# A change to a kernel

A Trainium2 kernel in raw Bass. Each change is traced through the code before it is run; then its result is given, and at the end why.

## The inputs

From the reference program:

~~~python
kernel_name = 'mk_sandwich_d2_jaxref_r4_773f9b'
~~~

The reference program's inputs, by name, type and shape:

~~~text
L0_attn_hidden_states: float32 [4, 512, 512]
L0_attn_in_proj_w: float32 [1024, 512]
L0_attn_gate_proj_w: float32 [1024, 512]
L0_attn_out_proj_w: float32 [512, 1024]
L0_attn_conv_weight: float32 [1024, 4]
L0_attn_conv_bias: float32 [1024]
L0_attn_dt_w: float32 [16, 64]
L0_attn_dt_b: float32 [16]
L0_attn_A_log: float32 [16, 64]
L0_attn_B: float32 [16, 64]
L0_attn_C: float32 [16, 64]
L0_attn_D: float32 [16, 64]
L0_ffn_gate_weight: float32 [8, 512]
L0_ffn_gate_up_weights: float32 [8, 704, 512]
L0_ffn_down_weights: float32 [8, 512, 352]
L0_ffn_shared_gate_up: float32 [1408, 512]
L0_ffn_shared_down: float32 [512, 704]
L1_attn_Wq: float32 [512, 2048]
L1_attn_Wk: float32 [512, 2048]
L1_attn_Wv: float32 [512, 2048]
L1_attn_Wa: float32 [512, 16]
L1_attn_ba: float32 [16]
L1_attn_Wb: float32 [512, 16]
L1_attn_bb: float32 [16]
L1_attn_Wg: float32 [512, 2048]
L1_attn_Wo: float32 [2048, 512]
L1_attn_qcw: float32 [2048, 4]
L1_attn_qcb: float32 [2048]
L1_attn_kcw: float32 [2048, 4]
L1_attn_kcb: float32 [2048]
L1_attn_vcw: float32 [2048, 4]
L1_attn_vcb: float32 [2048]
L1_attn_ln_w: float32 [128]
L1_attn_ln_b: float32 [128]
L1_ffn_switch_w: float32 [8, 262144]
L1_ffn_switch_b: float32 [8]
L1_ffn_w1: float32 [8, 32, 32]
L1_ffn_b1: float32 [8, 32]
L1_ffn_w2: float32 [8, 32, 32]
L1_ffn_b2: float32 [8, 32]
L1_ffn_w3: float32 [512, 512]
L1_ffn_b3: float32 [512]
~~~

## The kernel

This version passes the check below. Parts that the changes do not touch are left out, as marked.

~~~python
from contextlib import ExitStack
import concourse.bass as bass
from concourse import mybir
from concourse.alu_op_type import AluOpType as ALU
ACT = mybir.ActivationFunctionType
AX = mybir.AxisListType
F32 = mybir.dt.float32
U32 = mybir.dt.uint32
I32 = mybir.dt.int32
P = 128
DM = 512
KD = DM // P
NB = 4
SEQ = 512
# ... lines 15 to 18 left out
CT = INNER // P
TAPS = 4
NE = 8
FE = 352
FT = [(0, 128), (128, 128), (256, 96)]
NSH = 2
NX = NE + NSH
# ... lines 26 to 36 left out
GATED = len(FT) - 1
UNGATED = [f for f in range(NSH * len(FT)) if f != GATED]
KEPT = [NB - 2, NB - 1]
AHEAD = 5
class Program:
    def __init__(self, nc, io):
        self.nc, self.io = nc, io
        self.lasting = ExitStack()
# ... lines 45 to 49 left out
    def swdge_sem(self, name):
        return self.lasting.enter_context(self.nc.semaphore(name))
# ... lines 52 to 59 left out
    def sb(self, stack, name, shape, dt=F32):
        return stack.enter_context(self.nc.sbuf_tensor(name, shape, dt))
    def ps(self, stack, name, shape, dt=F32):
        return stack.enter_context(self.nc.psum_tensor(name, shape, dt))
def stand(e, passed):
    e.sem_inc(passed, 1)
# ... lines 66 to 74 left out
def rstd_vector(e, ve, t, g, var, step, n):
# ... lines 76 to 80 left out
    for i in range(3):
        e.wait_ge(step, n + 4 * i + 3)
        e.tensor_tensor(t, g, g, ALU.mult).then_inc(step, 1)
        e.wait_ge(step, n + 4 * i + 4)
        e.tensor_tensor(t, t, ve, ALU.mult).then_inc(step, 1)
        e.wait_ge(step, n + 4 * i + 5)
# ... lines 87 to 93 stand in the diff
    T1 = TAPS - 1
    RS = 15
    with ExitStack() as st:
        sb = lambda n, s: pr.sb(st, "a_" + n, s)
        ps = lambda n, s: pr.ps(st, "a_ps_" + n, s)
# ... lines 99 to 113 left out
        drive = sb("drive", [P, 2, SEQ])
        skip = sb("skip", [P, 2, SEQ])
        state = sb("state", [P, 2, SEQ])
        y = sb("y", [P, TPB, DM])
# ... lines 118 to 126 stand in the diff
        first_loaded, second_loaded, out_loaded = sem("first_weights_loaded"), sem("second_weights_loaded"), sem("out_weights_loaded")
        cols_loaded, shared_loaded = sem("columns_loaded"), sem("shared_loaded")
        head_mask, dt_made, exp_made, neg_made = sem("head_mask"), sem("dt_made"), sem("exp_made"), sem("neg_made")
        pj_ready, gt_ready, dt_ready, yo_ready = sem("pj_ready"), sem("gt_ready"), sem("dt_ready"), sem("yo_ready")
        tap_done = sem("tap_done")
        conv_step = sem("conv_step")
        gt_free = sem("gt_free")
        silu_done = sem("silu_done")
        soft_step = sem("soft_step")
        pos_done = sem("pos_done")
# ... lines 137 to 152 left out
        def _(e):
# ... lines 154 to 163 left out
            e.dma_start(s_gu0[:, :, 0:2 * FE], io["w_gu"][NE]).then_inc(shared_loaded, 16)
            e.dma_start(s_gu0[:, :, 2 * FE:2 * FE + NE], io["gate_w"]).then_inc(shared_loaded, 16)
# ... lines 166 to 176 left out
            e.wait_ge(shared_loaded, 16 * 2)
        @block.gpsimd
        def _(e):
# ... lines 180 to 196 left out
            for m in range(NB * CT):
                c = m % CT
                e.wait_ge(silu_done, m + 1)
# ... lines 200 to 203 left out
        def _(e):
            def turn_tile(i, c):
                j = i * TPB + c
                e.wait_ge(x_normed, j + 1)
                if j > 0:
                    e.wait_ge(xt_done, j)
                for k in range(KD):
                    mm = e.transpose(turned[:, k, :], yn[:, c, k * P:(k + 1) * P], con["ident"][:, :])
                mm.then_inc(turn_ready, 1)
            def turn(i):
                for c in range(TPB):
                    turn_tile(i, c)
            def project_in(m):
                b, c = m // CT, m % CT
                if m >= 2:
                    e.wait_ge(conv_step, (m - 1) * T1)
                for k in range(KD):
                    mm = e.matmul(pj[c % 2][:, :], w_in[:, k, c * P:(c + 1) * P], XT[:, b, k, :],
                                  start=(k == 0), stop=(k == KD - 1))
                mm.then_inc(pj_ready, 1)
            def project_gate(m):
# ... lines 225 to 227 left out
                for k in range(KD):
                    mm = e.matmul(gt[:, :], w_gate[:, k, c * P:(c + 1) * P], XT[:, b, k, :],
                                  start=(k == 0), stop=(k == KD - 1))
                mm.then_inc(gt_ready, 1)
            def step_size(m):
                c = m % CT
                e.wait_ge(silu_done, m + 1)
                if m >= 2:
                    e.wait_ge(pos_done, m - 1)
                e.matmul(dtp[c % 2][:, :], dt_mat[:, c, :], xc[:, c, :], start=True, stop=True).then_inc(dt_ready, 1)
            def out(b, t, lo, hi):
                if lo == 0 and b * TPB + t >= 2:
                    e.wait_ge(y_free, b * TPB + t - 1)
                for c in range(lo, hi):
# ... lines 242 to 248 left out
            turn(0)
# ... lines 250 to 254 left out
            for h in range(NH2):
# ... lines 256 to 262 left out
                if h in (1, 2):
                    project_in(m)
                    step_size(m - 1)
                    turn_tile(h, 1)
                    project_gate(m)
                    turn_tile(h, 2)
                    project_in(m + 1)
                    turn_tile(h, 3)
# ... lines 271 to 281 left out
                if b < 0:
                    turn_tile(h + 1, 0)
                    step_size(m + 2)
                else:
                    between = (lambda c: turn_tile(turned_in[h], c)) if h in turned_in else (lambda c: None)
# ... lines 287 to 289 left out
                    out(b, t, CT // 2, CT)
                    between(1)
                    step_size(m + 3)
                    out(b, t + 1, 0, CT // 2)
# ... lines 294 to 302 stand in the diff
            out(NB - 1, 3, 0, CT // 2)
# ... lines 304 to 310 stand in the diff
                            (dt_w, "dt_w"), (col_b, "col_b"), (col_c, "col_c"), (col_d, "col_d")):
                e.dma_start(t[:], io[name]).then_inc(cols_loaded, 16)
            def turn_tile(i, c):
                e.wait_ge(turn_ready, i * TPB + c + 1)
                e.activation(XT[:, i % NB, :, c * P:(c + 1) * P], turned[:, :, :], ACT.Copy).then_inc(xt_done, 1)
            def turn(i):
                for c in range(TPB):
                    turn_tile(i, c)
            def first(m):
                b, c = m // CT, m % CT
                e.wait_ge(pj_ready, m + 1)
                if m >= 2:
                    e.wait_ge(silu_done, m - 1)
                e.activation(conv[:, c % 2, :], pj[c % 2][:, :], ACT.Identity, bias=conv_b[:, c:c + 1],
# ... lines 325 to 329 left out
            def silu(m):
                c = m % CT
                e.wait_ge(conv_step, (m + 1) * T1)
# ... lines 333 to 335 left out
                e.activation(xc[:, c, :], conv[:, c % 2, :], ACT.Silu).then_inc(silu_done, 1)
            def step_size(m):
                c = m % CT
                z, s = dtp[c % 2][:, :], soft[:, c % 2, :]
# ... lines 340 to 343 left out
                e.activation(pos[:, c % 2, :], z, ACT.Relu, bias=dt_b[:, c:c + 1]).then_inc(pos_done, 1)
# ... lines 345 to 354 left out
            def take_y(b, t):
# ... lines 356 to 358 left out
                e.activation(y[:, t, :], yo[t % 2][:, :], ACT.Copy, scale=0.5).then_inc(y_free, 1)
            e.wait_ge(cols_loaded, 16 * 8)
            e.activation(exp_a[:, :], a_log[:, :], ACT.Exp).then_inc(exp_made, 1)
            turn(0)
            turned_in = {0: 1, 1: 2, 2: 3, 5: NB, 7: NB + 1}
            for h in range(NH2):
# ... lines 365 to 375 left out
                between = (lambda c: turn_tile(turned_in[h], c)) if h in turned_in else (lambda c: None)
# ... lines 377 to 424 left out
        def _(e):
# ... lines 426 to 469 left out
            def taps(m):
                c = m % CT
                e.wait_ge(tap_done, m + 1)
                for s in range(1, TAPS):
                    if s > 1:
                        e.wait_ge(conv_step, m * T1 + s - 1)
                    o = conv[:, c % 2, s:SEQ]
                    e.scalar_tensor_tensor(o, pj[c % 2][:, 0:SEQ - s], conv_w[:, c, TAPS - 1 - s:TAPS - s], o,
                                           ALU.mult, ALU.add).then_inc(conv_step, 1)
            def size(m):
                i = m % 2
                e.wait_ge(soft_step, 3 * m + 3)
                e.wait_ge(pos_done, m + 1)
# ... lines 483 to 485 left out
            def driven(m):
                c, i = m % CT, m % 2
                e.wait_ge(dt_done, m + 1)
                e.wait_ge(silu_done, m + 1)
# ... lines 490 to 622 left out
class KeptShared:
    def __init__(self, XT, s_gu0):
        tiles = XT[:, :, :, :].rearrange("p b k s -> p (b k) s")
        self.w_dn = tiles[:, NB * KD - NSH * len(FT):, :].rearrange("p (i f) d -> p i f d", i=NSH)
        gated = s_gu0[:, :, :].rearrange("p k f -> p (k f)")[:, 0:len(KEPT) * SEQ]
        self.gated = gated.rearrange("p (b s) -> p b s", b=len(KEPT))
        self.acts = tiles
    def act(self, b, f):
        j = KEPT.index(b)
        if f == GATED:
            return self.gated[:, j, :]
        return self.acts[:, j * len(UNGATED) + UNGATED.index(f), :]
class ExpertRows:
    def __init__(self, pr, stack):
# ... lines 637 to 643 stand in the diff
        sb = lambda n, s, dt=F32: pr.sb(st, "b_" + n, s, dt)
        ps = lambda n, s: pr.ps(st, "b_ps_" + n, s)
        sem = lambda n: pr.sem("b_" + n)
        shape = [P, NT, NE]
        t = route_tiles(sb, NT)
        s_gu1, s_dn = sb("s_gu1", [P, KD, 2 * FE]), sb("s_dn", [P, NSH, len(FT), DM])
        hs = [sb(f"hs{i}", [P, SEQ]) for i in range(2)]
        act = sb("act", [P, NF + NB - 1, SEQ])
        gate_rows = sb("gate_rows", [NE, NB, SEQ])
# ... lines 653 to 658 left out
        slot_f, at_f = sb("slot_f", [P, 2, NT]), sb("at_f", [P, 2, NT])
        tile_i, tile_f = sb("tile_i", [P, 2, NT], I32), sb("tile_f", [P, 2, NT])
        at = sb("at", [P, 2, NT], U32)
        tile_no, passed, expert_f = sb("tile_no", [P, NS]), sb("passed", [P, NS, NE - 1]), sb("expert_f", [P, NS])
# ... lines 663 to 671 stand in the diff
        rows_copied = sem("rows_copied")
        GW = FT[GATED][1]
        others = UNGATED
        tiles_of = [(b, GATED) for b in range(NB)] + [(b, f) for b in range(NB) for f in others]
        of_batch = lambda b, lo=0, hi=NF - 1: range(NB + (NF - 1) * b + lo, NB + (NF - 1) * b + hi)
        slot = lambda b, f: NF + b - 1 if f == GATED and b > 0 else f
# ... lines 678 to 686 left out
        g_ready, u_ready = sem("g_ready"), sem("u_ready")
        silu_done = sem("silu_done")
        act_done = sem("act_done")
# ... lines 690 to 695 left out
        def _(e):
            e.dma_start(s_gu1[:, :, :], io["w_gu"][NE + 1]).then_inc(s_gu_loaded, 16)
# ... lines 698 to 701 left out
            for x in range(NE):
                e.dma_start(w_gu[:, x], io["w_gu"][x]).then_inc(gu_loaded, 16)
# ... lines 704 to 711 left out
        def _(e):
            for s, k in ((route, 1), (act_done, 2), (y_ready, TPB), (y_copied, TPB), (y_stored[0], 16), (y_stored[1], 16)):
                e.sem_inc(s, k)
# ... lines 715 to 735 left out
            e.dma_start(rt.token[:, :], io["slot_token"].rearrange("(p t) o -> p (t o)", p=P)).then_inc(token_loaded, 16)
            pr.clear_retired(e)
            e.wait_ge(token_loaded, 16)
            for i in range(2):
                e.tensor_copy(rows_in.one_token[i][:, :], rt.token[:, i:i + 1]).then_inc(first_copied, 1)
            for i in range(2):
                e.wait_ge(first_copied, i + 1)
                e.indirect_dma_start(rows_in.x[i][:, :], None, io["xn"].rearrange("b s d -> (b s) d"),
                                     bass.IndirectOffsetOnAxis(rows_in.one_token[i][:, :], 0)).then_inc(rows_in.loaded[i], 16)
        @block.tensor
        def _(e):
            def gate_logits(b):
                e.wait_ge(rows_copied, b + 1)
                for c in range(TPB):
                    mm = e.transpose(logits[:, b * TPB + c, :], gate_rows[:, b, c * P:(c + 1) * P], con["ident"][0:NE, 0:NE])
                if b == NB - 1:
                    mm.then_inc(logits_ready, 1)
            def counts():
                e.wait_ge(chosen, 1)
                for dst, mask in ((earlier, "before"), (in_tile, "ones")):
                    mm = e.matmul(dst, con[mask][:, :], t["key"][:, :, :], start=True, stop=True)
                mm.then_inc(counts_ready, 1)
            def up(s):
# ... lines 759 to 771 stand in the diff
                i, width = f // len(FT), FT[f % len(FT)][1]
                return e.matmul(y_ps[c][:, :], act[0:width, slot(b, f), c * P:(c + 1) * P], s_dn[0:width, i, f % len(FT), :],
                                start=(f == GATED), stop=(f == NF - 1))
            def downs(b):
                acts_before = 2 + of_batch(b)[-1]
                e.wait_ge(act_done, acts_before)
                for c in range(TPB):
                    e.wait_ge(y_copied, TPB * b + c + 1)
                    for f in [GATED] + others[:-1]:
                        down(b, c, f)
# ... lines 782 to 791 stand in the diff
            counts()
            for s in of_batch(0, 4):
                up(s)
            e.wait_ge(s_dn_loaded, 16 * NSH)
# ... lines 796 to 802 left out
        @block.scalar
        def _(e):
            def silus(of):
                for s in of:
# ... lines 807 to 816 stand in the diff
                    e.wait_ge(y_stored[c % 2], 16 * (TPB // 2 * b + c // 2) + 16)
                    e.activation(y[c % 2][:, :], y_ps[c][:, :], ACT.Copy).then_inc(y_copied, 1)
            e.preload_act_table_set("silu_and_others")
            silus(range(NB + 2))
# ... lines 821 to 831 left out
        def _(e):
            def acts(of):
                for s in of:
                    b, f = tiles_of[s]
                    width = FT[f % len(FT)][1]
                    if f == 0 and b > 0 and b not in KEPT:
                        e.wait_ge(y_ready, TPB * b + TPB)
# ... lines 839 to 845 stand in the diff
            m = softmax_front(e, logits, t, shape, route, 1)
            m = softmax_back(e, t, shape, route, m + 1)
            m = top2(e, t["score"][:, :, :], shape, t, route, m)
            e.wait_ge(route, m)
            e.tensor_tensor(t["key"][:, :, :], t["one1"][:, :, :], t["one2"][:, :, :], ALU.add).then_inc(chosen, 1)
            def of_choice(dst, table, m):
                for k, one in enumerate(("one1", "one2")):
# ... lines 853 to 855 left out
                    e.tensor_reduce(dst[:, k, :], t["rest"][:, :, :], AX.X, ALU.add).then_inc(route, 1)
                    m += 2
                return m
            m = of_choice(rt.weight, t["score"][:, :, :], m)
# ... lines 860 to 885 left out
            e.tensor_copy(rt.slot[:, :, :], slot_f[:, :, :]).then_inc(route, 1)
            e.tensor_scalar(at_f[:, :, :], slot_f[:, :, :], float(NS), None, ALU.mult).then_inc(route, 1)
            e.wait_ge(route, m + 2)
            e.tensor_scalar(tile_i[:, :, :], rt.slot[:, :, :].bitcast(I32), P.bit_length() - 1, None, ALU.arith_shift_right).then_inc(route, 1)
# ... lines 890 to 902 left out
            e.tensor_copy(rt.expert[:, :], expert_f[0:1, :]).then_inc(route, 1)
            for b in range(1, NB):
                if b == NB - 1:
                    acts(of_batch(b, 0, NF - 2))
                    for k in KEPT:
                        e.tensor_copy(kept.act(k, GATED)[0:GW, :], act[0:GW, slot(k, GATED), :]).then_inc(gated_kept, 1)
# ... lines 909 to 911 left out
def phase_moe_experts(pr, con, w_gu, gu_loaded, rt, rows_in, kept):
    nc, io = pr.nc, pr.io
    NF = len(FT)
    with ExitStack() as st:
        sb = lambda n, s, dt=F32: pr.sb(st, "x_" + n, s, dt)
        ps = lambda n, s: pr.ps(st, "x_ps_" + n, s)
# ... lines 918 to 920 left out
        x, one_token, x_loaded = rows_in.x, rows_in.one_token, rows_in.loaded
        xT = two(sb, "xT", [P, KD, P])
        hs, act, actT = two(sb, "hs", [P, FE]), two(sb, "act", [P, FE]), two(sb, "actT", [P, NF, P])
        y = two(sb, "y", [P, DM])
        g_ps, u_ps = two(ps, "g", [P, SEQ]), two(ps, "u", [P, SEQ])
        xt_ps, at_ps = ps("xt", [P, KD, P]), ps("at", [P, KD, P])
        y_ps = two(ps, "y", [P, DM])
# ... lines 928 to 932 left out
        silu_done = sem("silu_done")
        act_done = sem("act_done")
# ... lines 935 to 948 left out
        def _(e):
# ... lines 950 to 955 left out
            for i in range(NSH):
                e.dma_start(kept.w_dn[:, i], io["w_dn"][NE + i]).then_inc(kept_loaded, 16)
# ... lines 958 to 962 left out
        def _(e):
            for s, k in ((xt_ready, 2), (act_done, 2), (y_copied, 2), (y_stored[0], 16), (y_stored[1], 16)):
                e.sem_inc(s, k)
            def gather(t, par, half):
                e.wait_ge(xt_ready, t + 1)
                stand(e, pr.waits_passed)
                e.tensor_copy(one_token[par][:, :], rt.token[:, bass.ds(t, 1)]).then_inc(copied, 1)
# ... lines 970 to 977 left out
        def _(e):
# ... lines 979 to 992 left out
            def tile(t, par, half):
                expert = e.value_load(rt.expert[0:1, bass.ds(t, 1)], min_val=0, max_val=NE - 1)
                e.wait_ge(xt_done, t + 1)
                e.wait_ge(act_done, t + 1)
# ... lines 997 to 1004 left out
                e.wait_ge(act_done, t + 3)
# ... lines 1006 to 1008 left out
            e.wait_ge(gu_loaded, 16 * NE)
# ... lines 1010 to 1013 left out
        def _(e):
            e.preload_act_table_set("silu_and_others")
            def copy_xT(t, par):
                e.wait_ge(xt_ready, t + 3)
                e.activation(xT[par][:, :, :], xt_ps[:, :, :], ACT.Copy).then_inc(xt_done, 1)
            def copy_y(t, par, half):
                e.wait_ge(y_ready, t + 1)
                e.wait_ge(y_stored[par], 16 * half + 16)
                e.activation(y[par][:, :], y_ps[par][:, :], ACT.Copy).then_inc(y_copied, 1)
            def tile(t, par, half):
                e.wait_ge(gu_ready, t + 1)
                e.activation(hs[par][:, :], g_ps[par][:, 0:FE], ACT.Silu).then_inc(silu_done, 1)
# ... lines 1026 to 1033 left out
        def _(e):
            def tile(t, par, half):
                e.wait_ge(gu_ready, t + 1)
                e.wait_ge(silu_done, t + 1)
                e.tensor_tensor(act[par][:, :], hs[par][:, :], u_ps[par][:, 0:FE], ALU.mult).then_inc(act_done, 1)
                e.wait_ge(at_ready, t + 1)
                for f0, n, width in ((0, NF - 1, P), (NF - 1, 1, FT[-1][1])):
                    e.tensor_copy(actT[par][0:width, f0:f0 + n, :], at_ps[0:width, f0:f0 + n, :]).then_inc(at_done, 1)
# ... lines 1042 to 1060 left out
def phase_moe_out(pr, con, XT, rt, tab, first, kept):
    nc, io = pr.nc, pr.io
    T1 = TAPS - 1
    UNITS = 3 * HG
    PJ = 3
    STAGES = 4
    with ExitStack() as st:
# ... lines 1068 to 1089 left out
        pj = [pr.ps(st, f"o_ps_pj{i}", [P, SEQ]) for i in range(PJ)]
        shared_loaded, x_loaded = [sem(f"shared_loaded{i}") for i in range(2)], [sem(f"x_loaded{i}") for i in range(2)]
# ... lines 1092 to 1102 left out
        middle_made, cum_copied, rows_ready, rows_copied, rows_stored = sem("middle_made"), sem("cum_copied"), sem("rows_ready"), sem("rows_copied"), sem("rows_stored")
        pj_ready, tap_done, conv_step, silu_done = sem("pj_ready"), sem("tap_done"), sem("conv_step"), sem("silu_done")
# ... lines 1105 to 1113 left out
        def _(e):
            def load(b):
                e.dma_start(shared[b % 2][:, :, :], rows(io["y_shared"], b)).then_inc(shared_loaded[b % 2], 16)
# ... lines 1117 to 1125 left out
            for b in range(NB):
# ... lines 1127 to 1129 left out
                e.dma_start(io["xt_d"][b], XT[:, b, :, :]).then_inc(xt_stored, 16)
# ... lines 1131 to 1151 left out
            e.wait_ge(rows_copied, 1)
# ... lines 1153 to 1160 left out
        def _(e):
            for b in range(NB):
                if b >= 2:
                    e.wait_ge(y_done, TPB * (b - 1))
                for c in range(TPB):
                    for k in range(2):
                        n = b * TPB + c
                        e.indirect_dma_start(picked[b % 2][k][:, c, :], None, io["y_slots"].rearrange("t p d -> (t p) d"),
                                             bass.IndirectOffsetOnAxis(rt.slot[:, k, n:n + 1], 0)).then_inc(picked_loaded[b % 2][c], 16)
# ... lines 1170 to 1180 left out
        def _(e):
            def down(i):
# ... lines 1183 to 1186 left out
                for f in order:
                    width = FT[f % len(FT)][1]
# ... lines 1189 to 1191 left out
            def turn(b):
                for c in range(TPB):
                    j = b * TPB + c
                    e.wait_ge(x_normed, j + 1)
                    if j >= 2:
                        e.wait_ge(xt_done, j - 1)
                    for k in range(KD):
                        mm = e.transpose(turned[c % 2][:, k, :], xn[:, c, k * P:(k + 1) * P], con["ident"][:, :])
                    mm.then_inc(turn_ready, 1)
            def gate_logits(b):
                e.wait_ge(ab_loaded, 32)
                e.wait_ge(xt_done, TPB * (b + 1))
                if b == 1:
                    e.wait_ge(z0_done, 1)
                for c in range(TPB):
                    for k in range(KD):
                        mm = e.matmul(z_ps[:, b * TPB + c, :], XT[:, b, k, c * P:(c + 1) * P], w_ab[:, k, :],
                                      start=(k == 0), stop=(k == KD - 1))
                mm.then_inc(z_ready, 1)
            def unit(u):
# ... lines 1212 to 1216 left out
                if u >= PJ:
                    e.wait_ge(conv_step, T1 * (u - PJ + 1))
# ... lines 1219 to 1259 left out
        def _(e):
            def scale(b, src, dst, mv_ready, mv, ln, rs, nb, ln_done, rstd, offset, normed):
# ... lines 1262 to 1267 left out
                for c in range(TPB):
                    e.activation(dst[:, c, :], src[:, c, :], ACT.Identity, bias=nb[:, c:c + 1], scale=rs[:, c:c + 1]).then_inc(normed, 1)
# ... lines 1270 to 1277 left out
            def take_turned(b):
                for c in range(TPB):
                    e.wait_ge(turn_ready, b * TPB + c + 1)
                    e.activation(XT[:, b, :, c * P:(c + 1) * P], turned[c % 2][:, :, :], ACT.Copy).then_inc(xt_done, 1)
# ... lines 1282 to 1288 left out
            def silu(u):
                e.wait_ge(conv_step, T1 * (u + 1))
                e.activation(dest(u), dest(u), ACT.Silu).then_inc(silu_done, 1)
            def take_down(i):
# ... lines 1293 to 1296 left out
                e.activation(first.conv[:, i % STAGES, :], pj[i % PJ][:, :], ACT.Copy).then_inc(down_copied, 1)
# ... lines 1298 to 1315 left out
            for b in range(1, NB):
# ... lines 1317 to 1326 left out
                if b == 2:
                    e.wait_ge(cum0_ready, 1)
                    e.activation(cum0, cum_ps[0][:, 0:TPB * HG], ACT.Copy).then_inc(cum0_copied, 1)
# ... lines 1330 to 1332 left out
                if b == 2:
                    e.wait_ge(row0_ready, 1)
                    e.activation(row0, cum_ps[2][0:TPB * HG, 0:P], ACT.Copy).then_inc(row0_copied, 1)
# ... lines 1336 to 1345 left out
            e.activation(cum.rearrange("p i m -> p (i m)"), cum_ps[0], ACT.Copy).then_inc(cum_copied, 1)
# ... lines 1347 to 1350 left out
            e.activation(cum_rows[:, :, :], turned[0][:, 0:2, :], ACT.Copy).then_inc(rows_copied, 1)
        @block.vector
        def _(e):
# ... lines 1354 to 1363 left out
            def sums(b):
                i = b % 2
                weight = lambda k, c: rt.weight[:, k, b * TPB + c:b * TPB + c + 1]
                e.wait_ge(shared_loaded[i], 16 * (b // 2 + 1))
# ... lines 1368 to 1382 left out
            def taps(u):
                m, h = u // HG, u % HG
                e.wait_ge(tap_done, u + 1)
                for s in range(1, TAPS):
                    if s > 1:
                        e.wait_ge(conv_step, T1 * u + s - 1)
                    o = dest(u)[:, s:SEQ]
                    e.scalar_tensor_tensor(o, pj[u % PJ][:, 0:SEQ - s], first.conv_t[0][:, m, h, TAPS - 1 - s:TAPS - s], o,
                                           ALU.mult, ALU.add).then_inc(conv_step, 1)
# ... lines 1392 to 1433 left out
            taps(UNITS - 1)
            e.wait_ge(logs_done, 2 * NG)
            e.wait_ge(cum_copied, 1)
# ... lines 1437 to 1448 stand in the diff
           ("gain", "decay_before", "decay_upto", "decay_all")}
    tab["not_yet"] = pr.sb(stack, "c_not_yet", [P, P])
    tab["G"] = pr.sb(stack, "c_G", [P, TPB, HG, P])
    tab["xs1"] = pr.sb(stack, "c_xs1", [P, KD, SEQ])
    return tab
def phase_delta(pr, con, XT, tab, given):
# ... lines 1455 to 1468 left out
    with ExitStack() as st:
        sb = lambda n, s: pr.sb(st, "c_" + n, s)
        ps = lambda n, s: pr.ps(st, "c_ps_" + n, s)
        sem = lambda n: pr.sem("c_" + n)
        w, conv_t = given.w, given.conv_t
        in_XT = [XT[:, b, :, :].rearrange("p c (h m) -> p c h m", h=HG) for b in range(NB)]
        ln_w, ln_b = sb("ln_w", [P, DH]), sb("ln_b", [P, DH])
        xs = [given.xs0, tab["xs1"]]
        heads = [given.heads, {m: sb(f"{m}T1", [P, HG, SEQ]) for m in "kq"}]
# ... lines 1478 to 1480 left out
        gain, before, upto, whole = ([tab[k][:, r // NB, r % NB] for r in range(NR)] for k in ("gain", "decay_before", "decay_upto", "decay_all"))
# ... lines 1482 to 1484 left out
        R, T = sb("R", [P, TPB, HG, P]), sb("T", [P, TPB, HG, P])
        kd = sb("kd", [P, TPB - 1, HG, DH])
        S = sb("S", [P, HG, DH])
# ... lines 1488 to 1500 left out
        pj = [ps(f"pj{i}", [P, SEQ]) for i in range(2)]
        kk_ps, kq_ps, d_ps, z_ps, r_ps, t_ps = (ps(k, [P, SEQ]) for k in ("kk", "kq", "d", "z", "r", "t"))
        by_head = lambda bank: bank[:, :].rearrange("p (h m) -> p h m", h=HG)
        kk, kq, d4, z4, r4, t4 = (by_head(x) for x in (kk_ps, kq_ps, d_ps, z_ps, r_ps, t_ps))
        gate_bank = lambda xb, i: z_ps if i == 1 else pj[(xb + i) % 2]
# ... lines 1506 to 1512 left out
        bank_of = [[pj[(s + u + (u > HG + 1)) % 2] for u in range(CONVS)] for s in range(2)]
# ... lines 1514 to 1528 left out
        conv_step = sem("conv_step")
        silu_done, v_first_done = sem("silu_done"), sem("v_first_done")
# ... lines 1531 to 1564 left out
        def _(e):
# ... lines 1566 to 1569 left out
            def w_here(m, hg):
                e.wait_ge(w_loaded[m], 16 * hg + 16)
                e.sem_inc(w_ready[m], NB)
# ... lines 1573 to 1577 left out
            e.sem_inc(cum_loaded, 16)
            for i in range(2):
                e.sem_inc(xs_loaded[i], 16)
                e.sem_inc(ct_loaded[i], 16)
            for m in "kqvg":
                e.sem_inc(w_loaded[m], 16)
            for m in "kqvg":
                w_here(m, 0)
            for r in range(NR):
# ... lines 1587 to 1596 left out
                if r + 2 < NR:
                    e.wait_ge(gp_ready, TPB * r + TPB)
                    e.wait_ge(conv_step, TAP_STEPS * (CONVS * (r + 1) + 2))
# ... lines 1600 to 1634 left out
        def _(e):
            for s, k in ((conv_step, (CONVS + 2) * TAP_STEPS), (silu_done, CONVS + 4), (ot_done, 2), (ot_stored, 16),
                         (pj_ready, CONVS), (tap_done, CONVS), (cum_masked, TPB), (G_biased, TPB)):
                e.sem_inc(s, k)
# ... lines 1639 to 1693 left out
        def _(e):
            def unit(q, xb, u, halves_=(0, 1), xs_at=None, ks=None):
                for half in halves_:
                    if half == 0:
# ... lines 1698 to 1709 left out
                        elif u == HG + 3:
                            e.wait_ge(conv_step, TAP_STEPS * (CONVS * q + u))
                        else:
                            e.wait_ge(conv_step, TAP_STEPS * (CONVS * q + u + 1))
# ... lines 1714 to 1717 left out
            def gate_piece(r, xb, i, last):
                if i == 0:
# ... lines 1720 to 1722 left out
                    e.wait_ge(conv_step, TAP_STEPS * (CONVS * (r + 1) + (2 if last else 4)))
# ... lines 1724 to 1728 left out
                else:
                    e.wait_ge(g_copied, TPB * r + i - 1)
                    if i == TPB - 1 and not last:
                        e.wait_ge(conv_step, TAP_STEPS * (CONVS * (r + 1) + 5))
# ... lines 1733 to 1735 left out
            def out_part(n, of):
                for h in of:
                    if h == 0:
                        e.wait_ge(ahead_loaded[n], 16)
                        if n == 0:
                            e.wait_ge(conv_step, TAP_STEPS * (CONVS * (NR - 1) + CONVS + 1))
# ... lines 1742 to 1758 left out
            def a_round(r, buf, half, last=False):
# ... lines 1760 to 1769 left out
                e.wait_ge(silu_done, CONVS * r + 2 * HG + 4)
# ... lines 1771 to 1796 left out
                e.wait_ge(silu_done, CONVS * r + CONVS + 4)
# ... lines 1798 to 1821 left out
                def r_blocks():
# ... lines 1823 to 1826 left out
                    if not last:
                        e.wait_ge(conv_step, TAP_STEPS * (CONVS * (r + 1) + HG + 2))
# ... lines 1829 to 1886 left out
                for c in range(TPB):
# ... lines 1888 to 1912 left out
                    if c == 0 and not last:
                        e.wait_ge(conv_step, TAP_STEPS * (CONVS * (r + 1) + 2 * HG))
# ... lines 1915 to 1939 left out
        def _(e):
# ... lines 1941 to 1943 left out
            def tap(q, buf, u, ct_at):
# ... lines 1945 to 1948 left out
                e.wait_ge(silu_done, CONVS * q + u + 1)
                e.activation(conv[:, u % 4, :], bank_of[buf][u][:, :], ACT.Identity, bias=conv_t[buf][:, m, h, TAPS:TAPS + 1],
                             scale=conv_t[buf][:, m, h, TAPS - 1:TAPS]).then_inc(tap_done, 1)
            def silu(q, buf, u):
                e.wait_ge(conv_step, TAP_STEPS * (CONVS * q + u + 3))
                e.activation(heads[buf]["kqv"[u // HG]][:, u % HG, :], conv[:, u % 4, :], ACT.Silu).then_inc(silu_done, 1)
            def store(n, dst):
                e.wait_ge(ot_ready, n + 1)
                e.wait_ge(ot_stored, 16 * n + 16)
                e.activation(oT[:, :, :], d4, ACT.Copy).then_inc(ot_done, 1)
                e.wait_ge(ot_done, n + 3)
                e.dma_start(dst, oT[:, :, :]).then_inc(ot_stored, 16)
# ... lines 1961 to 1973 left out
            def keep(n):
                e.wait_ge(ahead_ready, n + 1)
                e.activation(given.kept_out(n), ahead_bank[n][:, :], ACT.Copy).then_inc(ahead_kept, 1)
            ot_round = io["ot_d"].rearrange("g b c p h m -> (g b) c p h m")
            def a_round(r, buf, half, last=False):
# ... lines 1979 to 1991 left out
                for c in range(TPB):
# ... lines 1993 to 1998 left out
                    for q in range(TPB):
                        on_q = slice(32 * q, 32 * q + 32)
                        e.activation(corners[on_q, c, :, :], negL[on_q, c, :, on_q], ACT.Copy).then_inc(corner_cut, 1)
# ... lines 2002 to 2011 left out
                else:
                    for h in range(HG):
                        e.activation(vT_first[:, h, :], vT_first[:, h, :], ACT.Silu).then_inc(v_first_done, 1)
# ... lines 2015 to 2017 left out
                for c in range(TPB - 1):
# ... lines 2019 to 2021 left out
                    e.activation(negv[:, c], t4, ACT.Copy, scale=-1.0).then_inc(v_done, 1)
# ... lines 2023 to 2026 left out
                e.activation(negv[:, TPB - 1], t4, ACT.Copy, scale=-1.0).then_inc(v_done, 1)
# ... lines 2028 to 2030 left out
                def spread(dst, src, q, done):
                    on_q = slice(32 * q, 32 * q + 32)
                    e.activation(dst[on_q, :, :, on_q].rearrange("p c h m -> p (c h) m"),
                                 src[on_q].rearrange("p c h m -> p (c h) m"), ACT.Copy).then_inc(done, 1)
# ... lines 2035 to 2040 left out
                for b, (up, down) in enumerate(zip(even_of, odd_of)):
                    e.wait_ge(zl_ready, 4 * r + b + 1)
                    e.activation(Z[down, :, :, up], z_block[b][down], ACT.Copy).then_inc(zl_done, 1)
# ... lines 2044 to 2048 left out
                e.activation(R[even_of[1], :, :, odd_of[1]], r_block[1][even_of[1]], ACT.Copy).then_inc(rb_done, 1)
# ... lines 2050 to 2052 left out
                for p in range(PAIRS):
                    e.wait_ge(tl_ready, PAIRS * r + p + 1)
                    e.activation(T[upper_half, 2 * p:2 * p + 2, :, upper_half], t_pair[p][upper_half], ACT.Copy).then_inc(tl_done, 1)
                for p in range(PAIRS):
                    e.wait_ge(zl_ready, 4 * r + 3 + p)
                    e.activation(Z[lower_half, 2 * p:2 * p + 2, :, upper_half], z_pair[p][lower_half], ACT.Copy).then_inc(zl_done, 1)
# ... lines 2059 to 2238 left out
def phase_out(pr, con, XT, given):
# ... lines 2240 to 2242 left out
    with ExitStack() as st:
        sb = lambda n, s: pr.sb(st, "d_" + n, s)
        ps = lambda n, s: pr.ps(st, "d_ps_" + n, s)
# ... lines 2246 to 2299 left out
        z_ready, z_added, z_stats, z_means, z_step, z_normed, out_done = (sem("z_" + k) for k in ("ready", "added", "stats", "means", "step", "normed", "out_done"))
# ... lines 2301 to 2305 left out
        def _(e):
# ... lines 2307 to 2333 left out
            for dst, name in ((w1, "w1"), (w2, "w2"), (b1, "b1"), (b2, "b2")):
                e.dma_start(dst[:], io[name]).then_inc(loaded, 16)
# ... lines 2336 to 2373 left out
        def _(e):
# ... lines 2375 to 2385 left out
            def turn(n):
                e.wait_ge(x_normed, n + 1)
                if n >= 1:
                    e.wait_ge(xt_done, n)
                for k in range(KD):
                    mm = e.transpose(turned[:, k, :], xn[n % 2][:, k * P:(k + 1) * P], con["ident"][:, :])
                mm.then_inc(turn_ready, 1)
# ... lines 2393 to 2442 left out
            e.sem_inc(yo_ready, AHEAD)
# ... lines 2444 to 2489 left out
        def _(e):
            def take_turned(n):
                e.wait_ge(turn_ready, n + 1)
                e.activation(XT[:, n // TPB, :, n % TPB * P:(n % TPB + 1) * P], turned[:, :, :], ACT.Copy).then_inc(xt_done, 1)
            def scale(n, dst, src, means, mv, ln_done, ln, rstd, rs, offset, nb, normed):
# ... lines 2495 to 2500 left out
                e.activation(dst, src, ACT.Identity, bias=nb[:, 0:1], scale=rs[:, 0:1]).then_inc(normed, 1)
# ... lines 2502 to 2564 left out
        def _(e):
# ... lines 2566 to 2621 left out
            def choose(b):
                m = ROUTE_STEPS * b + ROUTE_BACK
                def pick(dst, table, of, step):
# ... lines 2625 to 2628 left out
                    e.tensor_reduce(dst, chosen[i][:, :, :], AX.X, ALU.add).then_inc(route, 1)
                    return step + 2
                def pick_bias(dst, table, of, step):
# ... lines 2632 to 2634 left out
                    e.tensor_reduce(dst, chosen[0][:, 0, :], AX.X, ALU.add).then_inc(route, 1)
                    return step + 2
                def by_block(dst, first, second, step):
                    e.wait_ge(route, step)
                    e.tensor_scalar(dst, t[first][:, 0, :], odd_block[:, 0:1], None, ALU.mult).then_inc(route, 1)
                    e.wait_ge(route, step + 1)
                    e.scalar_tensor_tensor(dst, t[second][:, 0, :], odd_block[:, 1:2], dst, ALU.mult, ALU.add).then_inc(route, 1)
# ... lines 2642 to 2771 left out
def program(nc, io):
# ... lines 2773 to 2780 left out
    pr = Program(nc, io)
    with pr.lasting as lasting:
        con = constants(pr, lasting)
        XT = pr.sb(lasting, "XT", [P, NB, KD, SEQ])
        with ExitStack() as first:
            rt = Routing(pr, first)
# ... lines 2787 to 2795 stand in the diff
                tab = gate_tables(pr, tables)
                phase_moe_out(pr, con, XT, rt, tab, given, kept)
                pr.retire_sems()
                phase_delta(pr, con, XT, tab, given)
            pr.retire_sems()
            phase_out(pr, con, XT, given)
def host_layout(d):
    import numpy as np
    col = lambda a: np.ascontiguousarray(np.asarray(a).reshape(CT, P).T)
# ... lines 2805 to 2812 left out
    o["conv_b"] = col(g["L0_attn_conv_bias"])
    o["dt_w"] = col(g["L0_attn_dt_w"])
    o["dt_b"] = col(np.repeat(g["L0_attn_dt_b"], 64))
    o["a_log"] = col(g["L0_attn_A_log"])
    o["col_b"], o["col_c"], o["col_d"] = col(g["L0_attn_B"]), col(g["L0_attn_C"]), col(g["L0_attn_D"])
    sgu, sdn = g["L0_ffn_shared_gate_up"], g["L0_ffn_shared_down"]
    fs = NSH * FE
    gu = np.concatenate([g["L0_ffn_gate_up_weights"]] + [
        np.concatenate([sgu[i * FE:(i + 1) * FE], sgu[fs + i * FE:fs + (i + 1) * FE]])[None] for i in range(NSH)])
    o["w_gu"] = np.ascontiguousarray(gu.transpose(0, 2, 1).reshape(NX, KD, P, 2 * FE).transpose(0, 2, 1, 3))
    dn = np.concatenate([g["L0_ffn_down_weights"]] + [sdn[None, :, i * FE:(i + 1) * FE] for i in range(NSH)])
    rows_in = np.zeros((NX, len(FT) * P, DM), dn.dtype)
    rows_in[:, :FE] = dn.transpose(0, 2, 1)
    o["w_dn"] = np.ascontiguousarray(rows_in.reshape(NX, len(FT), P, DM).transpose(0, 2, 1, 3))
# ... lines 2827 to 2857 left out
~~~

## The check

Each version is built for the chip and then run in the instruction-level simulator with its race detector on. The run must end, and the outputs must be finite and agree with the reference within bounds. A version can fail by a data race, a semaphore race, a deadlock, NaN or inf, wrong values, a read of memory that it has not written, or a refusal by the build. The simulator fills memory that was never written with NaN and refuses most reads of bytes that still belong to an earlier tile.

## Change 1, to the kernel above

~~~diff
--- before.py
+++ after.py
@@ -87,7 +87,7 @@
         e.tensor_scalar(t, t, -0.5, 1.5, ALU.mult, ALU.add).then_inc(step, 1)
         e.wait_ge(step, n + 4 * i + 6)
         e.tensor_tensor(g, g, t, ALU.mult).then_inc(step, 1)
-def phase_ssm(pr, con, XT, s_gu0):
+def phase_ssm(pr, con, XT, s_gu0, early):
     nc, io = pr.nc, pr.io
     NH2 = 2 * NB
     HT = CT // 2
@@ -118,9 +118,8 @@
         x, yn = sb("x", [P, TPB, DM]), sb("yn", [P, TPB, DM])
         st_, mv = sb("st", [P, TPB, 6]), sb("mv", [P, TPB, 2])
         ve, rt, rs = sb("ve", [P, TPB]), sb("rt", [P, TPB]), sb("rs", [P, TPB])
-        pj = [ps(f"pj{i}", [P, SEQ]) for i in range(2)]
+        pj, dtp = early[0:2], early[2:4]
         gt = ps("gt", [P, SEQ])
-        dtp = [ps(f"dtp{i}", [P, SEQ]) for i in range(2)]
         yo = [ps(f"yo{i}", [P, DM]) for i in range(2)]
         turned = ps("tp", [P, KD, P])
         made = sem("constants_made")
@@ -294,9 +293,16 @@
                     between(2)
                     out(b, t + 1, CT // 2, CT)
                     between(3)
+            def shared_up(b, dst, col, n):
+                for k in range(KD):
+                    e.matmul(dst[0:n, :], s_gu0[:, k, col:col + n], XT[:, b, k, :], start=(k == 0), stop=(k == KD - 1))
+            lo, width = FT[GATED]
             out(NB - 1, 0, 0, CT)
             out(NB - 1, 1, 0, CT)
             out(NB - 1, 2, 0, CT // 2)
+            e.wait_ge(shared_loaded, 16 * 2)
+            e.wait_ge(conv_step, NB * CT * T1)
+            shared_up(0, pj[0], lo, width)
             turn_tile(NB + 2, 0)
             out(NB - 1, 2, CT // 2, CT)
             turn_tile(NB + 2, 1)
@@ -304,7 +310,14 @@
             turn_tile(NB + 2, 2)
             out(NB - 1, 3, CT // 2, CT)
             turn_tile(NB + 2, 3)
-            turn(NB + 3)
+            e.wait_ge(pos_done, NB * CT)
+            shared_up(0, dtp[0], FE + lo, width + NE)
+            turn_tile(NB + 3, 0)
+            shared_up(1, pj[1], lo, width)
+            turn_tile(NB + 3, 1)
+            shared_up(1, dtp[1], FE + lo, width + NE)
+            turn_tile(NB + 3, 2)
+            turn_tile(NB + 3, 3)
         @block.scalar
         def _(e):
             for t, name in ((conv_w, "conv_w"), (conv_b, "conv_b"), (dt_b, "dt_b"), (a_log, "a_log"),
@@ -637,7 +650,7 @@
         self.x = [pr.sb(stack, f"x_x{i}", [P, DM]) for i in range(2)]
         self.one_token = [pr.sb(stack, f"x_one_token{i}", [P, 1], U32) for i in range(2)]
         self.loaded = [pr.swdge_sem(f"x_x_loaded{i}") for i in range(2)]
-def phase_moe_shared(pr, con, XT, w_gu, gu_loaded, rt, s_gu0, rows_in, kept):
+def phase_moe_shared(pr, con, XT, w_gu, gu_loaded, rt, s_gu0, rows_in, kept, early):
     nc, io = pr.nc, pr.io
     NF = NSH * len(FT)
     with ExitStack() as st:
@@ -663,9 +676,9 @@
         token_id = sb("token_id", [P, NT], I32)
         no_token = sb("no_token", [P, NS], U32)
         one_at, one_id = [sb(f"one_at{k}", [P, 1], U32) for k in range(2)], sb("one_id", [P, 1], I32)
-        g_ps = [ps(f"g{i}", [P, SEQ]) for i in range(2)]
-        u_ps = [ps(f"u{i}", [P, SEQ]) for i in range(2)]
         y_ps = [ps(f"y{i}", [P, DM]) for i in range(TPB)]
+        g_of = lambda s: y_ps[3] if s == 2 else early[s % 2]
+        u_of = lambda s: y_ps[1] if s == 2 else early[2 + s % 2]
         as_tiles = lambda bank: bank[:, 0:NT * NE].rearrange("p (t e) -> p t e", e=NE)
         logits, earlier, in_tile = as_tiles(y_ps[0]), as_tiles(y_ps[1]), as_tiles(y_ps[2])
         s_gu_loaded, s_dn_loaded = sem("s_gu_loaded"), sem("s_dn_loaded")
@@ -759,13 +772,14 @@
                 b, f = tiles_of[s]
                 lo, width = FT[f % len(FT)]
                 s_gu = s_gu0 if f < len(FT) else s_gu1
-                e.wait_ge(act_done, s + 1)
-                if 2 <= s < NB + 2:
+                if s > 2:
+                    e.wait_ge(act_done, s + 1)
+                if 2 < s < NB + 2:
                     e.wait_ge(rows_copied, s - 1)
-                for dst, col, ready in ((g_ps, lo, g_ready), (u_ps, FE + lo, u_ready)):
-                    n = width + NE if f == GATED and dst is u_ps else width
+                for dst, col, ready in ((g_of(s), lo, g_ready), (u_of(s), FE + lo, u_ready)):
+                    n = width + NE if f == GATED and ready is u_ready else width
                     for k in range(KD):
-                        mm = e.matmul(dst[s % 2][0:n, :], s_gu[:, k, col:col + n], XT[:, b, k, :],
+                        mm = e.matmul(dst[0:n, :], s_gu[:, k, col:col + n], XT[:, b, k, :],
                                       start=(k == 0), stop=(k == KD - 1))
                     mm.then_inc(ready, 1)
             def down(b, c, f):
@@ -782,10 +796,11 @@
                 e.wait_ge(act_done, acts_before + 1)
                 for c in range(TPB):
                     down(b, c, NF - 1).then_inc(y_ready, 1)
-            for s in range(NB + 2):
+            e.sem_inc(g_ready, 2)
+            e.sem_inc(u_ready, 2)
+            for s in range(2, NB + 2):
                 up(s)
-                if s >= 2:
-                    gate_logits(s - 2)
+                gate_logits(s - 2)
             e.wait_ge(s_gu_loaded, 16)
             for s in of_batch(0, 2, 4):
                 up(s)
@@ -807,10 +822,10 @@
                     f = tiles_of[s][1]
                     width = FT[f % len(FT)][1]
                     e.wait_ge(g_ready, s + 1)
-                    e.activation(hs[s % 2][0:width, :], g_ps[s % 2][0:width, :], ACT.Silu).then_inc(silu_done, 1)
+                    e.activation(hs[s % 2][0:width, :], g_of(s)[0:width, :], ACT.Silu).then_inc(silu_done, 1)
                     if f == GATED:
                         e.wait_ge(u_ready, s + 1)
-                        e.activation(gate_rows[:, s, :], u_ps[s % 2][GW:GW + NE, :], ACT.Copy).then_inc(rows_copied, 1)
+                        e.activation(gate_rows[:, s, :], u_of(s)[GW:GW + NE, :], ACT.Copy).then_inc(rows_copied, 1)
             def copies(b):
                 for c in range(TPB):
                     e.wait_ge(y_ready, TPB * b + c + TPB + 1)
@@ -839,7 +854,7 @@
                     e.wait_ge(u_ready, s + 1)
                     e.wait_ge(silu_done, s + 1)
                     dst = kept.act(b, f) if b in KEPT and f != GATED else act[:, slot(b, f), :]
-                    e.tensor_tensor(dst[0:width, :], hs[s % 2][0:width, :], u_ps[s % 2][0:width, :], ALU.mult).then_inc(act_done, 1)
+                    e.tensor_tensor(dst[0:width, :], hs[s % 2][0:width, :], u_of(s)[0:width, :], ALU.mult).then_inc(act_done, 1)
             acts(range(NB + 2))
             e.wait_ge(prefer_made, NE + 2)
             e.wait_ge(logits_ready, 1)
@@ -1437,12 +1452,13 @@
             e.wait_ge(G0_biased, TPB)
             flat = lambda a: a[:, :, :, :, :].rearrange("p g b c h -> p (g b c h)")
             e.tensor_tensor(flat(tab["gain"]), flat(log_beta), cum.rearrange("p i m -> p (i m)"), ALU.subtract).then_inc(tables_done, 1)
-def phase_moe(pr, con, XT, rt, s_gu0, kept):
+def phase_moe(pr, con, XT, rt, s_gu0, kept, early, banks):
     with ExitStack() as weights:
         w_gu = pr.sb(weights, "b_w_gu", [P, NE, KD, 2 * FE])
         gu_loaded = pr.sem("b_gu_loaded")
         rows_in = ExpertRows(pr, weights)
-        phase_moe_shared(pr, con, XT, w_gu, gu_loaded, rt, s_gu0, rows_in, kept)
+        phase_moe_shared(pr, con, XT, w_gu, gu_loaded, rt, s_gu0, rows_in, kept, early)
+        banks.close()
         phase_moe_experts(pr, con, w_gu, gu_loaded, rt, rows_in, kept)
 def gate_tables(pr, stack):
     tab = {k: pr.sb(stack, k + "_all", [P, NG, NB, TPB, HG]) for k in
@@ -2787,9 +2803,11 @@
             with ExitStack() as shared:
                 s_gu0 = pr.sb(shared, "s_gu0", [P, KD, 2 * FE + NE])
                 kept = KeptShared(XT, s_gu0)
-                phase_ssm(pr, con, XT, s_gu0)
+                banks = ExitStack()
+                early = [pr.ps(banks, f"early{i}", [P, SEQ]) for i in range(4)]
+                phase_ssm(pr, con, XT, s_gu0, early)
                 pr.retire_sems()
-                phase_moe(pr, con, XT, rt, s_gu0, kept)
+                phase_moe(pr, con, XT, rt, s_gu0, kept, early, banks)
             pr.retire_sems()
             given = DeltaInput(pr, first)
             with ExitStack() as tables:
~~~

### Trace

1. The hunks in order.
- `phase_ssm` takes `early`.
- `pj, dtp = early[0:2], early[2:4]` replaces four local PSUM banks.
- The tensor tail gains `shared_up` and waits on `shared_loaded`, `conv_step` and `pos_done`. It writes `pj[0]`, `dtp[0]`, `pj[1]` and `dtp[1]`, and `turn(NB + 3)` is split into tiles.
- `phase_moe_shared` takes `early`; `g_ps`/`u_ps` become `g_of(s)`/`u_of(s)`, with `y_ps[3]` and `y_ps[1]` used for s = 2.
- `up` drops the `act_done` wait for s <= 2 and the `rows_copied` wait for s = 2.
- The tensor queue starts with `e.sem_inc(g_ready, 2)` and `e.sem_inc(u_ready, 2)`, and its loop runs from 2.
- Scalar and vector reads follow `g_of`/`u_of`.
- `phase_moe` closes `banks` between its two phases.
- `program` allocates the four `early` banks.

2. PSUM space. Each [P, 512] fp32 tile is 2 KiB per partition, one bank. In `phase_ssm`: 4 early + `gt` + 2 `yo` + `turned` = 8. In `phase_moe_shared`: 4 early + 4 `y_ps` = 8. In the experts phase, after `banks.close()`: 2 g + 2 u + xt + at + 2 y = 8. The total never exceeds the eight banks.

3. Is `pj` free when `shared_up(0, pj[0], lo, width)` writes it? `taps` adds T1 = 3 to `conv_step` per m, so `e.wait_ge(conv_step, NB * CT * T1)` needs the last tap of the last m. Each `taps(m)` first waits `tap_done` >= m + 1, which follows the scalar read of `pj`. Both readers are therefore finished. For `dtp`, `e.wait_ge(pos_done, NB * CT)` needs the last Relu, and the scalar queue is strict FIFO. The printed uses close here.

4. Is XT ready? Batch 0's normalized rows are turns with i = NB, j = 16..19, so they need `xt_done` >= 20. The scalar table places i = NB + 1 at h = 7. The tensor engine's `turn_tile(5, c)` waits `xt_done` >= 20..23 before the tail; the tensor table itself is left out, but the scalar's order must match it. Batch 1 needs 24, which `turn_tile(NB + 2, 0)` waits for (j = 24) ahead of `shared_up(1, pj[1], ...)`. Later turns write XT slots 2 and 3 only.

5. Are the weights and columns right? `lo, width` = 256, 96. The gate columns are 256..352 and the up columns 608..712, and the tile is 2 * 352 + 8 = 712 wide. The tensor engine waits `shared_loaded` >= 32, the full count of both DMAs, so intermediate counts cannot pass it. The operands are SBUF inputs and a PSUM output of at most 104 partitions, which is legal. Whether left-out sync lines delay those loads is not shown.

6. Do the early matmuls finish before their readers, given that `shared_up` has no increment? `turn_tile(NB + 3, 3)` comes later on the tensor queue and increments `turn_ready`, which the scalar engine waits for. The Trainium skill's TensorE page states that matmuls complete in program order. The scalar engine is thus ordered after all of `shared_up`, and vector's first read follows scalar's `silu_done`. Hence `sem_inc(g_ready, 2)`, although only a sequencer increment, does no harm here.

7. Counts in `g_ready` and `u_ready`: they start at 2, so silus 0 and 1 wait for 1 and 2, and silu 2 waits for 3, produced by `up(2)`. No off-by-one appears.

8. Banks used by s = 2. `up(2)` writes `y_ps[3]` and `y_ps[1]`. `counts()` writes `y_ps[1]` only after `chosen`, which vector raises after all the first acts and after `logits_ready`. `gate_logits` writes `y_ps[0]`. The downs come after `act_done` waits. These banks are free of conflict. The scalar copy of rows 96..104 and the vector read of rows 0..96 lie in different quadrants.

9. What else did the removed wait protect? The old `e.wait_ge(act_done, s + 1)` at s = 2 asked for 3. With the preset of 2, that meant act 0 was done. It guarded the PSUM bank, now replaced, but `hs` still has two buffers: `hs = [sb(f"hs{i}", [P, SEQ]) for i in range(2)]`. Does anything else stop silu 2 from overwriting `hs[0]`?
- The scalar queue at s = 0 does silu into `hs[0][0:96]`, waits `u_ready` >= 1 and copies gate rows. At s = 1 it does the same with `hs[1]`. At s = 2 it waits only `g_ready` >= 3, then writes `e.activation(hs[s % 2][0:width, :], ...)`, which is `hs[0][0:96]`.
- The tensor queue reaches `up(2)` straight after the two `sem_inc` lines. For s = 2 both `if s > 2` and `if 2 < s < NB + 2` are false. `gate_logits(0)` comes after `up(2)`.
- The vector queue's act 0 waits `u_ready` >= 1 and `silu_done` >= 1, then reads `hs[0][0:96]` and only afterwards increments `act_done`.

No wait on scalar, nor on tensor before `up(2)`, concerns vector's progress. The read of `hs[0]` by act 0 and its rewrite by silu 2 are unordered. All of `silus`, `up` and `acts` is printed for these trips, so no omitted wait can supply the edge.

10. Later trips: at s = 3, `up(3)` waits `act_done` >= 4, preset 2 plus acts 0 and 1, so `hs[1]` is safe for silu 3. At s = 5 the wait is 6, acts 0..3, so `hs[1]` is again safe. Only s = 2 is exposed.

11. A second effect: the gpsimd preset `(act_done, 2)` used to precede every act because `up(0)` waited for it. Acts 0 to 2 may now increment before the preset. Does `act_done` >= 4 still mean what it should? Without the preset at most 3 is reachable before `up(3)`, so 4 still implies the preset and acts 0 and 1. Yet either act 1 or the preset may be the increment that crosses 4, which a semaphore check might report.

12. Weighing: the `hs[0]` overlap is unordered on every schedule, and a detector that follows order rather than timing finds it even when act 0 happens to finish first. It lies near the start of the shared phase, while the looser `act_done` preset still yields a sound count and is a secondary risk. The forecast is a data race between scalar's silu 2 and vector's act 0 on `hs[0]`.

Verdict before the run: it fails with a data race (chance of passing: 6 in 100).

### Result

The version failed with a data race.

~~~text
RaceCondition: Single-core race (core 0)
WRITE(b_hs0) without proper synchronization with prior op READ(b_hs0) which is DVE instruction #568, but this WRITE is only synchronized with DVE instructions through #567.
Prior Instruction I-3697 : DVE TensorTensor wait:S[b_silu_done]>=1 out=[dt.float32@b_act_set+1024:[[4608, 96], [1, 512]]] in=[dt.float32@b_hs0_set:[[512, 96], [1, 512]], dt.float32@early2_set:[[512, 96], [1, 512]]] op=AluOpType.mult  update:S[b_act_done]++1
Current Instruction I-3618 : ACT Activation wait:S[b_g_ready]>=3 out=[dt.float32@b_hs0_set:[[512, 96], [1, 512]]] in=[dt.float32@b_ps_y3_set:[[512, 96], [1, 512]], 0, 1, 0] func=ActivationFunctionType.Silu  update:S[b_silu_done]++1
~~~

## Trying a fix

Step 9 found it: I-3618 is silu 2, I-3697 is act 0, DVE #568, both on `b_hs0`. A repair owes silu 2 act 0's completion; waiting on scalar keeps `up(2)` early. Step 11's late preset leaves that count's order open, so tensor takes the preset first.

~~~diff
--- before.py
+++ after.py
@@ -797,4 +797,5 @@
                 for c in range(TPB):
                     down(b, c, NF - 1).then_inc(y_ready, 1)
+            e.wait_ge(act_done, 2)
             e.sem_inc(g_ready, 2)
             e.sem_inc(u_ready, 2)
@@ -823,4 +824,6 @@
                     width = FT[f % len(FT)][1]
                     e.wait_ge(g_ready, s + 1)
+                    if s == 2:
+                        e.wait_ge(act_done, 3)
                     e.activation(hs[s % 2][0:width, :], g_of(s)[0:width, :], ACT.Silu).then_inc(silu_done, 1)
                     if f == GATED:
~~~

Act 0 needs `u_ready`, now raised after `act_done` reached 2, so every act follows the preset. Count 3 then means preset plus act 0, and act 1's uncounted increment follows both. Act 0 needs nothing from silu 2, so no cycle forms. `up(3)` still gets its 4. Memory use is unchanged. The main risk is a hidden fault in left-out lines, such as bank reuse in the experts phase. Chance of passing: 85 in 100.

The patched version passed the check.

The run confirms the patch on the simulator; the patched version was not run on a chip. The wait for 3 on scalar cures the fault. By value alone that wait is enough, since before silu 2 acts 0 and 1 give at most 2 without the preset. The tensor wait for 2 puts the preset before every act: without it, act 1's uncounted increment would be ordered after neither the wait for 3 nor the preset that this wait counts, though by value it could not take the preset's place. With the tensor wait kept, `up(2)` could carry the wait for 3 in scalar's place, at the price of holding back its matmuls. That variant was not run.

## Why change 1 failed

In the passing kernel, `up(s)` ran `e.wait_ge(act_done, s + 1)` for every s, and `g_ready` carried that order to scalar. The rule is that a two-deep buffer may be rewritten only after its last reader is ordered before the writer.

A chip can be harmed: the code has no ordering, and the Trainium skill's architecture page says engines run in parallel unless a semaphore stands between them. Whether the overlap occurs depends on timing; not run.

The trace in hindsight. Step 9 decided it and holds. Step 11 says that 4 "still implies the preset and acts 0 and 1", which holds: 4 is the preset of 2 plus two acts, in vector's order. "Either act 1 or the preset may be the increment that crosses 4" holds too. Its open doubt was whether a semaphore check would report this. The rule is that an increment which a wait does not count races when it is ordered neither after the wait nor after the increments that the wait counts, and the wait's value can be met with it in place of one of them. For the wait for 4 in `up(3)`, nothing printed orders act 2's increment after the wait or after the preset, but without the preset at most 3 is reachable, so act 2's increment cannot take its place. So by that rule change 1 held no semaphore race at this wait, and the value 4 was sound; the message shown reports only the data race. The patch fixes that order too, since its tensor wait puts the preset before every act. Steps 4 and 5 leaned on left-out lines.

To carry over. When a tile moves to fresh PSUM banks and its wait is dropped for that reason, list every buffer the wait also protected, such as a two-deep SBUF buffer written later by another engine that was ordered only through the dropped wait.
